# Expert up-projection bias moved from a matmul into the Gelu activation, with bias columns carried beside the W1 weights, a new weight-buffer depth, and tokens fetched and transposed one slot ahead

A Trainium2 kernel in raw Bass, reviewed for correctness before it was run.

## The reference

~~~python
import numpy as np
import jax
import jax.numpy as jnp
def _softmax(x, axis=-1):
    return jax.nn.softmax(x, axis=axis)
def _gelu(x):
    return jax.nn.gelu(x, approximate=True)
def _silu(x):
    return jax.nn.silu(x)
def _sigmoid(x):
    return jax.nn.sigmoid(x)
def _layernorm(x, axis=-1, eps=1e-05):
    m = jnp.mean(x, axis=axis, keepdims=True)
    v = jnp.var(x, axis=axis, keepdims=True)
    return (x - m) / jnp.sqrt(v + eps)
def _scatter_add(tgt, idx, src, axis=0):
    return tgt.at[idx].add(src)
def _segment_sum(src, seg, n):
    return jax.ops.segment_sum(src, seg, n)
kernel_name = 'mk_adaln_ffn_d1_seqx_r8_e84202'
def setup_inputs(seed: int=0):
    np.random.seed(seed)
    _w = jnp.asarray
    def _rec_inputs():
        import jax
        import jax.numpy as jnp
        _rk = jax.random.key(seed)
        x = 7.22e-05 + 1 * jax.random.normal(jax.random.fold_in(_rk, 1), (32, 128, 128), jnp.float32)
        _lenS = 128 - jax.random.randint(jax.random.fold_in(_rk, 7), (32,), 0, max(1, 128 // 4) + 1, jnp.int32)
        _lenS2 = 128 - jax.random.randint(jax.random.fold_in(_rk, 8), (32,), 0, max(1, 128 // 4) + 1, jnp.int32)
        cond_512 = 0.0061147 + 1.02565 * jax.random.normal(jax.random.fold_in(_rk, 11), (32, 64), jnp.float32)
        return (x, cond_512)
    x, cond_512 = _rec_inputs()
    def _L0_cond_setup():
        import jax, jax.numpy as jnp
        import numpy as np
        import math
        HEAD_NUM = 16
        EPS = 1e-08
        def modulated_linear(x, s, aff_w, aff_b, w, b):
            style = s @ aff_w.T + aff_b
            w_mod = w[None, :, :] * style[:, None, :]
            demod = jax.lax.rsqrt(jnp.sum(w_mod * w_mod, axis=2) + EPS)
            w_mod = w_mod * demod[:, :, None]
            return jnp.einsum('bni,boi->bno', x, w_mod) + b
        key = jax.random.key(seed)
        ks = jax.random.split(key, 6)
        B, N, F, S = (8, 128, 128, 64)
        return {'x': jax.random.normal(ks[0], (B, N, F), dtype=jnp.float32), 's': jax.random.normal(ks[1], (B, S), dtype=jnp.float32), 'k_aff_w': jax.random.normal(ks[2], (F, S), dtype=jnp.float32) * 0.02, 'k_aff_b': jnp.ones((F,), dtype=jnp.float32), 'k_w': jax.random.normal(ks[3], (F, F), dtype=jnp.float32) * 0.02, 'k_b': jnp.zeros((F,), dtype=jnp.float32), 'o_aff_w': jax.random.normal(ks[4], (F, S), dtype=jnp.float32) * 0.02, 'o_aff_b': jnp.ones((F,), dtype=jnp.float32), 'o_w': jax.random.normal(ks[5], (F, F), dtype=jnp.float32) * 0.02, 'o_b': jnp.zeros((F,), dtype=jnp.float32)}
    _L0_cond_all = _L0_cond_setup()
    _L0_cond_in = {k: v for k, v in _L0_cond_all.items() if k in ('k_aff_w', 'k_aff_b', 'k_w', 'k_b', 'o_aff_w', 'o_aff_b', 'o_w', 'o_b')}
    del _L0_cond_all
    def _L0_ffn_setup():
        import jax, jax.numpy as jnp
        import numpy as np
        E = 8
        TOP_K = 2
        H = 128
        F = 512
        LN_EPS = 1e-12
        key = jax.random.key(seed)
        ks = jax.random.split(key, 9)
        s = lambda k, shape, scale: jax.random.normal(k, shape, dtype=jnp.float32) * scale
        return {'hidden_states': s(ks[0], (4, 256, H), 1.0), 'Wr': s(ks[1], (E, H), 0.02), 'br': jnp.zeros((E,), jnp.float32), 'W1': s(ks[2], (E, F, H), 0.02), 'b1': jnp.zeros((E, F), jnp.float32), 'W2': s(ks[3], (E, H, F), 0.02), 'b2': jnp.zeros((E, H), jnp.float32), 'ln_w': jnp.ones((H,), jnp.float32), 'ln_b': jnp.zeros((H,), jnp.float32)}
    _L0_ffn_all = _L0_ffn_setup()
    _L0_ffn_in = {k: v for k, v in _L0_ffn_all.items() if k in ('Wr', 'br', 'W1', 'b1', 'W2', 'b2', 'ln_w', 'ln_b')}
    del _L0_ffn_all
    return {'x': x, 'cond_512': cond_512, 'L0_cond_k_aff_w': _L0_cond_in['k_aff_w'], 'L0_cond_k_aff_b': _L0_cond_in['k_aff_b'], 'L0_cond_k_w': _L0_cond_in['k_w'], 'L0_cond_k_b': _L0_cond_in['k_b'], 'L0_cond_o_aff_w': _L0_cond_in['o_aff_w'], 'L0_cond_o_aff_b': _L0_cond_in['o_aff_b'], 'L0_cond_o_w': _L0_cond_in['o_w'], 'L0_cond_o_b': _L0_cond_in['o_b'], 'L0_ffn_Wr': _L0_ffn_in['Wr'], 'L0_ffn_br': _L0_ffn_in['br'], 'L0_ffn_W1': _L0_ffn_in['W1'], 'L0_ffn_b1': _L0_ffn_in['b1'], 'L0_ffn_W2': _L0_ffn_in['W2'], 'L0_ffn_b2': _L0_ffn_in['b2'], 'L0_ffn_ln_w': _L0_ffn_in['ln_w'], 'L0_ffn_ln_b': _L0_ffn_in['ln_b']}
def reference(x, cond_512, L0_cond_k_aff_w, L0_cond_k_aff_b, L0_cond_k_w, L0_cond_k_b, L0_cond_o_aff_w, L0_cond_o_aff_b, L0_cond_o_w, L0_cond_o_b, L0_ffn_Wr, L0_ffn_br, L0_ffn_W1, L0_ffn_b1, L0_ffn_W2, L0_ffn_b2, L0_ffn_ln_w, L0_ffn_ln_b):
    import jax
    import jax.numpy as jnp
    def _L0_cond_ref(x, s, k_aff_w, k_aff_b, k_w, k_b, o_aff_w, o_aff_b, o_w, o_b):
        import jax, jax.numpy as jnp
        import numpy as np
        import math
        HEAD_NUM = 16
        EPS = 1e-08
        def modulated_linear(x, s, aff_w, aff_b, w, b):
            style = s @ aff_w.T + aff_b
            w_mod = w[None, :, :] * style[:, None, :]
            demod = jax.lax.rsqrt(jnp.sum(w_mod * w_mod, axis=2) + EPS)
            w_mod = w_mod * demod[:, :, None]
            return jnp.einsum('bni,boi->bno', x, w_mod) + b
        B, N, F = x.shape
        H = HEAD_NUM
        D = F // H
        kx = modulated_linear(x, s, k_aff_w, k_aff_b, k_w, k_b)
        kx = kx.reshape(B, N, H, D)
        q = k = v = kx
        scores = jnp.einsum('bnhd,bnjd->bnhj', q, k) / math.sqrt(D)
        A = jax.nn.softmax(scores, axis=-1)
        out = jnp.einsum('bnhj,bnjd->bnhd', A, v).reshape(B, N, F)
        out = modulated_linear(out, s, o_aff_w, o_aff_b, o_w, o_b)
        return out
    def _L0_ffn_ref(hidden_states, Wr, br, W1, b1, W2, b2, ln_w, ln_b):
        import jax, jax.numpy as jnp
        import numpy as np
        E = 8
        TOP_K = 2
        H = 128
        F = 512
        LN_EPS = 1e-12
        bsz, seqlen, h = hidden_states.shape
        x = hidden_states.reshape(-1, h)
        logits = x @ Wr.T + br
        topk_vals, topk_idx = jax.lax.top_k(logits, TOP_K)
        topk_w = jax.nn.softmax(topk_vals, axis=-1)
        out = jnp.zeros_like(x)
        for e in range(E):
            cw = jnp.sum(topk_w * (topk_idx == e), axis=-1)
            y = jax.nn.gelu(x @ W1[e].T + b1[e], approximate=False) @ W2[e].T + b2[e]
            out = out + cw[:, None] * y
        z = out + x
        mu = jnp.mean(z, axis=-1, keepdims=True)
        var = jnp.mean(jnp.square(z - mu), axis=-1, keepdims=True)
        z = (z - mu) * jax.lax.rsqrt(var + LN_EPS) * ln_w + ln_b
        return z.reshape(bsz, seqlen, h)
    x = x + _L0_ffn_ref(_L0_cond_ref(x, cond_512, L0_cond_k_aff_w, L0_cond_k_aff_b, L0_cond_k_w, L0_cond_k_b, L0_cond_o_aff_w, L0_cond_o_aff_b, L0_cond_o_w, L0_cond_o_b), L0_ffn_Wr, L0_ffn_br, L0_ffn_W1, L0_ffn_b1, L0_ffn_W2, L0_ffn_b2, L0_ffn_ln_w, L0_ffn_ln_b)
    return x
_drawn_inputs = setup_inputs
def setup_inputs(seed=0):
    import zlib
    import numpy as np
    out = dict(_drawn_inputs(seed))
    spreads = {'L0_cond_k_aff_b': (1.0, 0.2),
     'L0_cond_k_b': (0.0, 0.1),
     'L0_cond_o_aff_b': (1.0, 0.2),
     'L0_cond_o_b': (0.0, 0.1),
     'L0_ffn_br': (0.0, 0.1),
     'L0_ffn_b1': (0.0, 0.454),
     'L0_ffn_b2': (0.0, 0.1),
     'L0_ffn_ln_w': (1.0, 0.2),
     'L0_ffn_ln_b': (0.0, 0.1)}
    factors = {}
    for name, (base, spread) in spreads.items():
        noise = np.random.default_rng([zlib.crc32(name.encode()), seed]).standard_normal(out[name].shape)
        drawn = base * np.exp(spread * noise) if base else spread * noise
        out[name] = jnp.asarray(drawn.astype(out[name].dtype))
    for name, factor in factors.items():
        out[name] = (out[name] * factor).astype(out[name].dtype)
    return out
~~~

## The kernel before

This version passed the check below.

Parts that the change does not touch are left out, as marked.

~~~python
import math
from contextlib import ExitStack
import concourse.bass as bass
from concourse import mybir
class Chain:
    def __init__(self, engine, sem):
        self.engine, self.sem, self.n = engine, sem, 0
    def __call__(self, ins):
        self.n += 1
        ins.then_inc(self.sem, 1)
        self.engine.wait_ge(self.sem, self.n)
def adaln_ffn(nc, x, cond, k_aff_w, k_aff_b, k_w, k_b, o_aff_w, o_aff_b, o_w, o_b, Wr, br, W1, b1, W2, b2,
              ln_w, ln_b, out):
    f32, i32, u32, bf16 = mybir.dt.float32, mybir.dt.int32, mybir.dt.uint32, mybir.dt.bfloat16
    ALU, ACT, AX = mybir.AluOpType, mybir.ActivationFunctionType, mybir.AxisListType
    B, N, F = x.shape
    S = cond.shape[1]
    E, FF = W1.shape[0], W1.shape[1]
    Q = FF // 128
    H = 16
    D = F // H
    J = 4
    C = B // J
    R = H // 2 + 1
    GROUPS = (3, 3, 2)
    G, GC = len(GROUPS), max(GROUPS)
    FIRST = [sum(GROUPS[:g]) for g in range(G)]
    TOP = 2
    KS = [TOP * J * n + E - 1 for n in GROUPS]
    K = max(KS)
    SLOT0 = [sum(KS[:g]) for g in range(G)]
    TURN = 12
    LAG = 14
    STORE = 8
    GT = GC * J
    RESULT = 2
    NX = 8
    NB = 4
    DEMOD_EPS, LN_EPS = 1e-8, 1e-12
    SCALE = 1.0 / math.sqrt(D)
    xs = [nc.dram_tensor(f"xs{p}", (E * GT * 128, F), f32, kind="Internal").ap() for p in range(2)]
    ys = [nc.dram_tensor(f"ys{g}", (KS[g] * 128, F), f32, kind="Internal").ap() for g in range(G)]
    w1s = nc.dram_tensor("w1s", (E * F, FF), f32, kind="Internal").ap()
    b12d = nc.dram_tensor("b12d", (E, 3, FF + F), bf16, kind="Internal").ap()
    with ExitStack() as ctx:
        def sb(name, shape, dt=f32):
            return ctx.enter_context(nc.sbuf_tensor(name, shape, dt))
        def pb(name):
            return ctx.enter_context(nc.psum_tensor(name, [128, 512], f32))
        def sem(name):
            return ctx.enter_context(nc.semaphore(name))
# ... lines 52 to 56 left out
        before = sb("before", [128, 128], bf16)
        ones_b = sb("ones_b", [128, 128], bf16)
        iota_e = sb("iota_e", [128, E])
        full = sb("full", [128, GC * J])
# ... lines 61 to 63 left out
        kwT, owT = sb("kwT", [F, F]), sb("owT", [F, F])
        cols = sb("cols", [F, 4])
        wrT = sb("wrT", [F, E])
        affT, condT = sb("affT", [S, 2, F]), sb("condT", [S, B])
        style, style2, dsum, dtmp, demod = (sb(n, [F, 2, B]) for n in ("style", "style2", "dsum", "dtmp", "demod"))
        w2T = sb("w2T", [128, E, Q, F])
        FB = FF + F
        P = 3
        b12p = sb("b12p", [128, E, 2, 128], bf16)
        q_rows = sb("q_rows", [128, Q, 128], bf16)
        xall, zall = sb("xall", [128, B, F]), sb("zall", [128, B, F])
        w01 = sb("w01", [128, B, TOP])
        xT, kT, oT, zT = (sb(n, [F, J, N]) for n in ("xT", "kT", "oT", "zT"))
        kk = sb("kk", [128, 2, J, 2, F])
        prod = sb("prod", [128, J, R, F])
        S2 = sb("S2", [128, J, R, 2, H])
        SF = sb("SF", [128, J, H, H])
# ... lines 81 to 84 left out
        raw = av[:, :, :, :].rearrange("p j h f -> p (j h f)")
        w1 = raw[:, 0:E * FF].rearrange("p (e q h) -> p e q h", e=E, q=Q)
        w2 = raw[:, E * FF:2 * E * FF].rearrange("p (e f) -> p e f", e=E)
        lg, top, topf = sb("lg", [128, J, E]), sb("top", [128, J, 8]), sb("topf", [128, J, 8])
        topi = sb("topi", [128, J, 8], u32)
# ... lines 90 to 104 left out
        begun = sb("begun", [1, K, E])
        nbeg, sexp = sb("nbeg", [1, K]), sb("sexp", [1, K])
        opened = sb("opened", [1, K, E])
        open_at, tile_no, tile_x = (sb(n, [1, K]) for n in ("open_at", "tile_no", "tile_x"))
        slot_exp = sb("slot_exp", [1, sum(KS)], i32)
        slot_tile = sb("slot_tile", [1, sum(KS)], i32)
        big = sb("big", [128, max((NX + 2 * STORE) * F, E * FF + 5 * FB // 2)])
        xg = big[:, 0:NX * F].rearrange("p (k f) -> p k f", k=NX)
        yb = big[:, NX * F:(NX + 2 * STORE) * F].rearrange("p (u k f) -> p u k f", u=2, k=STORE)
        w1T = big[:, 0:E * FF].rearrange("p (e f) -> p e f", e=E)
        b12 = big[0:E, E * FF:E * FF + FB]
        b12s = (big[0:E, E * FF + FB:E * FF + FB + 3 * FB // 2].bitcast(bf16)
                .rearrange("e (a f) -> e a f", a=3))
        b12r = prod[0:E, 0, :, :].rearrange("e r f -> e (r f)")
        b12r = [b12r[:, n * FB:(n + 1) * FB] for n in range(1)] + [prod[0:E, 1, 0:FB // F].rearrange("e r f -> e (r f)")]
        xgT = sb("xgT", [F, 2, 128])
        w1b = sb("w1b", [F, NB, FF])
        h = sb("h", [128, 2, Q, 128])
        yg = sb("yg", [128, 2, TOP, J, F])
        zeros = yg[:, :, :, :, :].rearrange("p a b c f -> p (a b c f)")
        acc = sb("acc", [128, J, F])
        stats = sb("stats", [128, J, 6])
        mv = sb("mv", [128, J, 2])
# ... lines 128 to 130 left out
        kaw, oaw = res[:, 1, 0, 0:S], res[:, 1, 1, 0:S]
        pX, pO, pZ, pR, pG, pY = (pb(n) for n in ("pX", "pO", "pZ", "pR", "pG", "pY"))
        pH = [pb("pH0"), pb("pH1")]
        pxg, py = pG[:, 0:128], pY[:, 0:F]
        plg = pR[:, 0:J * E].rearrange("p (j e) -> p j e", e=E)
        prank = pR[:, 32:32 + J * E].rearrange("p (j e) -> p j e", e=E)
        pcount = pR[:, 64:64 + E]
        def tiles(p):
            return p[:, :].rearrange("p (j n) -> p j n", j=J)
        names = ["w_in", "bias_in", "b12_kept", "b12_placed", "w12_in", "w1_stored", "zero_set", "const0", "const1",
                 "wt_ps", "wt_ready", "b12_split", "style_ps", "style_ready", "dsum_ps", "std_ready", "demod_ready",
                 "wT_ps", "wT_ready",
                 "xT_ps", "xT_ready", "kT_ps", "kT_ready", "k_ps", "kk_ready", "s_ready", "dup_ready", "sf_ready",
                 "dif_ready", "prob_ready", "av_ready", "o_ps", "oT_ready", "z_ps", "zT_ready", "zt_ps", "z_ready",
                 "lg_ps", "gap_ready", "eg_ready", "picked_ready", "rank_ps", "placed", "aimed", "slots_ready", "rows_ready",
                 "xg_ps", "xgT_ready", "h_ps", "h_ready", "y_ps", "y_ready",
                 "acc_used", "cen_ready", "fin_ready",
                 "dve_chain",]
# ... lines 149 to 151 left out
        scattered = [sem(f"scattered{n}") for n in range(2)]
        xg_in = [sem(f"xg_in{n}") for n in range(NX)]
        w1b_in = [sem(f"w1b_in{n}") for n in range(NB)]
        y_stored = [sem(f"y_stored{n}") for n in range(2)]
        gathered = [sem(f"gathered{n}") for n in range(2)]
# ... lines 157 to 159 left out
        for g in range(G):
            after = [place0[-1] + KS[g - 1]] if g else []
            place0.append(max(after + [(FIRST[g] + GROUPS[g]) * TURN + LAG]))
        TURNS = -(-(place0[-1] + KS[-1]) // TURN)
# ... lines 164 to 173 left out
        LATE = range(FIRST[-1], C)
# ... lines 175 to 181 left out
        def stores(g):
            return sum(-(-k // STORE) for k in KS[:g + 1])
        with nc.Block() as block:
            @block.sync
            def _(sp):
                def load(dst, src, done):
                    sp.dma_start(dst, src).then_inc(done, 16)
                def load_x(c0, c1, done):
                    load(xall[:, c0 * J:c1 * J], x[c0 * J:c1 * J].rearrange("b n f -> n b f"), done)
                load(kw, k_w, s["w_in"])
                load(ow, o_w, s["w_in"])
                load(kaw, k_aff_w, s["w_in"])
                load(oaw, o_aff_w, s["w_in"])
                load(cond_sb[:, :], cond, s["w_in"])
                load(wr[:, :], Wr, s["w_in"])
                for n, v in enumerate((k_aff_b, k_b, o_aff_b, o_b)):
                    load(rows[n:n + 1, :], v.unsqueeze(0), s["w_in"])
                load(w1, W1.rearrange("e (q f) h -> f e q h", q=Q), s["w12_in"])
                load(w2, W2.rearrange("e h f -> h e f"), s["w12_in"])
                load_x(1, C, x_in[1])
                load(br_sb[:, :], br.unsqueeze(0), s["bias_in"])
                load(b12[:, 0:FF], b1, s["bias_in"])
                load(b12[:, FF:FF + F], b2, s["bias_in"])
                load(lnw[:, :], ln_w.unsqueeze(0).broadcast_to([128, F]), s["bias_in"])
                load(lnb[:, :], ln_b.unsqueeze(0).broadcast_to([128, F]), s["bias_in"])
                sp.wait_ge(s["zero_set"], 1)
                width = 2 * TOP * J * F
                for p in range(2):
                    xz = xs[p].rearrange("(p r) f -> p (r f)", p=128)
                    for n in range(0, E * GT * F, width):
                        load(xz[:, n:n + width], zeros, zeroed[p])
                sp.wait_ge(s["b12_split"], 1)
                load(b12d, b12s, s["b12_kept"])
                sp.wait_ge(s["b12_kept"], 16)
                for q in range(Q):
                    load(b12p[P * q:P * q + P, :, 0], b12d[:, :, 128 * q:128 * q + 128].rearrange("e a f -> a e f"),
                         s["b12_placed"])
                load(b12p[0:P, :, 1], b12d[:, :, FF:FB].rearrange("e a f -> a e f"), s["b12_placed"])
                sp.wait_ge(s["wT_ready"], 2 * E)
                load(w1s.rearrange("(e h) f -> h e f", h=F), w1T, s["w1_stored"])
                sp.wait_ge(s["w1_stored"], 16)
                sp.wait_ge(s["b12_placed"], 16 * (Q + 1))
                for g in range(G):
                    sp.wait_ge(s["slots_ready"], g + 1)
                    for n in range(SLOT0[g], SLOT0[g] + KS[g]):
                        expert = sp.value_load(slot_exp[0:1, n:n + 1], min_val=0, max_val=E - 1)
                        if n >= NB:
                            sp.wait_ge(s["h_ps"], n - NB + 1)
                        load(w1b[:, n % NB], w1s[bass.ds(expert * F, F), :], w1b_in[n % NB])
                        tile = sp.value_load(slot_tile[0:1, n:n + 1], min_val=0, max_val=E * GT - 1)
                        if n >= NX:
                            sp.wait_ge(s["xg_ps"], n - NX + 1)
                        if n == SLOT0[g]:
                            sp.wait_ge(scattered[g % 2], 16 * TOP * J * sum(GROUPS[g % 2:g + 1:2]))
                        load(xg[:, n % NX], xs[g % 2][bass.ds(tile * 128, 128), :], xg_in[n % NX])
                for c in LATE:
                    sp.wait_ge(s["fin_ready"], c + 1)
                    load(out[c * J:c * J + J].rearrange("b n f -> n b f"), res[:, c % 2], late_done[c % 2])
                for c in range(C):
                    sp.wait_ge(*chunk_stored(c))
            @block.gpsimd
            def _(pool):
                GP = nc.gpsimd
                GP.memset(ident[:, :], 0.0)
                GP.memset(before[:, :], 1.0)
                GP.memset(ones_b[:, :], 1.0)
                GP.memset(ones[:, :], 1.0)
                GP.memset(q_rows[:, :, :], 1.0)
                GP.memset(lower[:, :, :], 1.0)
                GP.memset(b12p[:, :, :, :], 0.0)
                GP.memset(zeros, 0.0).then_inc(s["zero_set"], 1)
                GP.iota(iota_e[:, :], [[1, E]], base=0, channel_multiplier=0, allow_small_or_imprecise_dtypes=True)
                GP.iota(region[:, :], [[GT * 128, E]], base=0, channel_multiplier=0,
                        allow_small_or_imprecise_dtypes=True)
                GP.iota(full[:, :], [[128, GC * J]], base=0, channel_multiplier=0, allow_small_or_imprecise_dtypes=True)
                GP.iota(slotno[:, :], [[1, K]], base=0, channel_multiplier=0,
                       allow_small_or_imprecise_dtypes=True).then_inc(s["const0"], 1)
                pool.wait_ge(s["const0"], 1)
                GP.affine_select(out=ident[:, :], in_=ident[:, :], compare_op=ALU.not_equal, fill=1.0, base=0,
                                pattern=[[-1, 128]], channel_multiplier=1)
                GP.affine_select(out=q_rows[:, :, :], in_=q_rows[:, :, :], compare_op=ALU.is_ge, fill=0.0, base=0,
                                 pattern=[[-P, Q], [0, 128]], channel_multiplier=1).then_inc(s["const0"], 1)
                pool.wait_ge(s["const0"], 2)
                GP.affine_select(out=q_rows[:, :, :], in_=q_rows[:, :, :], compare_op=ALU.is_gt, fill=0.0, base=P,
                                 pattern=[[P, Q], [0, 128]], channel_multiplier=-1)
                GP.affine_select(out=before[:, :], in_=before[:, :], compare_op=ALU.is_gt, fill=0.0, base=0,
                                pattern=[[1, 128]], channel_multiplier=-1)
                GP.affine_select(out=lower[:, :, :], in_=lower[:, :, :], compare_op=ALU.is_gt, fill=0.0, base=0,
                                pattern=[[1, E], [-1, E]], channel_multiplier=0).then_inc(s["const1"], 1)
                pool.wait_ge(s["bias_in"], 16 * 5)
                def scatter(c):
                    g, a = group_of(c)
                    pool.wait_ge(s["aimed"], c + 1)
                    pool.wait_ge(s["z_ready"], c + 1)
                    if a == 0:
                        pool.wait_ge(zeroed[g % 2], 16 * -(-E * GT // (2 * TOP * J)))
                    if a == 0 and g >= 2:
                        pool.wait_ge(s["xg_ps"], SLOT0[g - 1])
                    for t in range(TOP):
                        for j in range(J):
                            index = bass.IndirectOffsetOnAxis(ap=row_x[:, c, t, j:j + 1], axis=0)
                            GP.indirect_dma_start(xs[g % 2], index, zall[:, c * J + j, :], None
                                                 ).then_inc(scattered[g % 2], 16)
                def gather(c):
                    g, a = group_of(c)
                    if c == 0:
                        pool.wait_ge(zeroed[1], 16 * -(-E * GT // (2 * TOP * J)))
                    if a == 0:
                        pool.wait_ge(s["rows_ready"], g + 1)
                        for u in range(2):
                            pool.wait_ge(y_stored[u], 16 * ((stores(g) + 1 - u) // 2))
                    if c >= 2:
                        pool.wait_ge(s["acc_used"], c - 1)
                    for t in range(TOP):
                        for j in range(J):
# ... lines 297 to 299 left out
                def store_out(c):
                    pool.wait_ge(s["fin_ready"], c + 1)
                    pool.dma_start(out[c * J:c * J + J].rearrange("b n f -> n b f"), res[:, c % 2]
                                   ).then_inc(out_done[c % 2], 16)
# ... lines 304 to 311 left out
            def _(act):
                A = nc.scalar
                act.dma_start(xall[:, 0:J], x[0:J].rearrange("b n f -> n b f")).then_inc(x_in[0], 16)
                def per_batch(c, dst, src, scales, which, bias, done):
                    for j in range(J):
                        b = c * J + j
# ... lines 318 to 332 left out
                def mirror(c):
                    act.wait_ge(s["s_ready"], c + 1)
                    A.copy(S2[:, :, 1:R, 1], S2[:, :, 1:R, 0]).then_inc(s["dup_ready"], 1)
                    A.copy(SF[:, :, 0:R], S2[:, :, :, 0])
# ... lines 337 to 358 left out
                def store_results(g, k):
                    if (k + 1) % STORE and k + 1 != KS[g]:
                        return
                    k0 = k - k % STORE
                    m = stores(g - 1) + k // STORE
                    act.wait_ge(s["y_ready"], SLOT0[g] + k + 1)
                    act.dma_start(ys[g].rearrange("(k t) f -> t k f", t=128)[:, k0:k + 1],
                                  yb[:, m % 2, 0:k - k0 + 1]).then_inc(y_stored[m % 2], 16)
                def tokens_in(n):
                    act.wait_ge(s["xg_ps"], n + 1)
                    if n >= 2:
                        act.wait_ge(s["h_ps"], n - 1)
                    A.copy(xgT[:, n % 2], pxg).then_inc(s["xgT_ready"], 1)
                def results_out(g, k):
                    n, m = SLOT0[g] + k, stores(g - 1) + k // STORE
                    act.wait_ge(s["y_ps"], n + 1)
                    if m >= 2:
                        act.wait_ge(y_stored[m % 2], 16 * (m // 2))
                    A.copy(yb[:, m % 2, k % STORE], py).then_inc(s["y_ready"], 1)
                def slot(g, k):
                    n = SLOT0[g] + k
                    if k == 0:
                        tokens_in(n)
                    act.wait_ge(s["h_ps"], n + 1)
                    if n >= 2:
                        act.wait_ge(s["y_ps"], n - 1)
                    A.activation(h[:, n % 2].rearrange("p q t -> p (q t)"), pH[n % 2][:, :], ACT.Gelu
                                 ).then_inc(s["h_ready"], 1)
                    if k + 1 < KS[g]:
                        tokens_in(n + 1)
                    if k:
                        results_out(g, k - 1)
                        store_results(g, k - 1)
                    if k + 1 == KS[g]:
                        results_out(g, k)
                        store_results(g, k)
                def expert_weights(e):
                    for n, dst in enumerate((w1T[:, e], w2T[:, e].rearrange("f q h -> f (q h)"))):
                        act.wait_ge(s["wT_ps"], 2 * e + n + 1)
                        A.copy(dst, pH[n][:, :]).then_inc(s["wT_ready"], 1)
                act.wait_ge(s["style_ready"], 1)
                style_tokens(0)
                act.wait_ge(s["style_ready"], 2)
                A.activation(dtmp[:, :, :], dsum[:, :, :], ACT.Sqrt).then_inc(s["std_ready"], 1)
                expert_weights(0)
                act.wait_ge(s["demod_ready"], 1)
                demod_keys(0)
                expert_weights(1)
# ... lines 407 to 447 left out
            def _(dve):
                V = nc.vector
                link = Chain(dve, s["dve_chain"])
                dve.wait_ge(s["wt_ps"], 1)
                V.tensor_copy(kwT[:, :], pX[:, 0:128])
                V.tensor_copy(owT[:, :], pX[:, 128:256])
                V.tensor_copy(cols[:, :], pX[:, 256:260])
                V.tensor_copy(wrT[:, :], pX[:, 264:264 + E])
                V.tensor_copy(affT[:, :, :], pG[0:S, 0:256].rearrange("s (a f) -> s a f", a=2))
                V.tensor_copy(condT[:, :], pG[0:S, 256:256 + B]).then_inc(s["wt_ready"], 1)
                dve.wait_ge(s["wt_ready"], 1)
                V.tensor_tensor(out=kwT2, in0=kwT[:, :], in1=kwT[:, :], op=ALU.mult)
                V.tensor_tensor(out=owT2, in0=owT[:, :], in1=owT[:, :], op=ALU.mult)
                dve.wait_ge(s["style_ps"], 1)
                V.tensor_tensor(out=style[:, 0], in0=pO[:, 0:B], in1=cols[:, 0:1].broadcast_to([F, B]), op=ALU.add)
                link(V.tensor_tensor(out=style[:, 1], in0=pO[:, B:2 * B], in1=cols[:, 2:3].broadcast_to([F, B]),
                                     op=ALU.add))
                V.tensor_tensor(out=style2[:, :, :], in0=style[:, :, :], in1=style[:, :, :], op=ALU.mult
                                ).then_inc(s["style_ready"], 1)
                dve.wait_ge(s["dsum_ps"], 1)
                V.tensor_scalar(out=dsum[:, :, :], in0=pZ[:, 0:2 * B].rearrange("p (a b) -> p a b", a=2),
                                scalar1=DEMOD_EPS, scalar2=None, op0=ALU.add).then_inc(s["style_ready"], 1)
                dve.wait_ge(s["std_ready"], 1)
                def rsqrt(out_, v, sd, t):
                    link(V.reciprocal(sd, sd))
# ... lines 473 to 475 left out
                    return V.tensor_tensor(out=out_, in0=t, in1=sd, op=ALU.mult)
                rsqrt(demod[:, :, :], dsum[:, :, :], dtmp[:, :, :], style2[:, :, :]).then_inc(s["demod_ready"], 1)
                def window(half, j0, nj, dist):
                    whole = kk[:, :, :, :, :]
                    return bass.AP(tensor=whole.tensor, offset=kk[:, half, j0].offset,
                                   ap=[list(whole.ap[0]), [2 * F, nj], [D, dist], [1, F]])
                def scores(c):
                    dve.wait_ge(s["kk_ready"], c + 1)
                    link(V.tensor_tensor(out=prod[:, :, :, :], in0=kk[:, c % 2, :, 0:1].broadcast_to([128, J, R, F]),
                                         in1=window(c % 2, 0, J, R), op=ALU.mult))
                    V.tensor_reduce(out=S2[:, :, :, 0],
                                    in_=prod[:, :, :, :].rearrange("p j r (h d) -> p j r h d", d=D), axis=AX.X,
                                    op=ALU.add).then_inc(s["s_ready"], 1)
                def split_biases():
                    dve.wait_ge(s["bias_in"], 16 * 5)
                    dve.wait_ge(s["s_ready"], 1)
                    link(V.tensor_copy(b12s[:, 0], b12))
                    link(V.tensor_tensor(out=b12r[0], in0=b12, in1=b12s[:, 0], op=ALU.subtract))
                    link(V.tensor_copy(b12s[:, 1], b12r[0]))
                    link(V.tensor_tensor(out=b12r[1], in0=b12r[0], in1=b12s[:, 1], op=ALU.subtract))
                    V.tensor_copy(b12s[:, 2], b12r[1]).then_inc(s["b12_split"], 1)
                    dve.wait_ge(s["b12_split"], 1)
                def less_max(c):
                    dve.wait_ge(s["sf_ready"], c + 1)
                    link(V.tensor_reduce(out=mx[:, :, :], in_=SF[:, :, :, :].rearrange("p j s h -> p j h s"),
                                         axis=AX.X, op=ALU.max))
                    V.tensor_tensor(out=dif[:, :, :, :], in0=SF[:, :, :, :],
                                    in1=mx[:, :, :].unsqueeze(2).broadcast_to([128, J, H, H]), op=ALU.subtract
                                    ).then_inc(s["dif_ready"], 1)
                def normalise(c):
                    dve.wait_ge(s["prob_ready"], c + 1)
                    p = prob[:, c % 2]
                    link(V.tensor_reduce(out=rs[:, :, :], in_=p.rearrange("p j s h -> p j h s"), axis=AX.X,
# ... lines 509 to 512 left out
                def attend(c, j):
                    dve.wait_ge(s["o_ps"], J * c + j + 1)
                    p = prob[:, c % 2, j].unsqueeze(3).broadcast_to([128, H, H, D])
                    v = window(c % 2, j, 1, H)
                    v = bass.AP(tensor=v.tensor, offset=v.offset, ap=[list(v.ap[0]), [D, H], [D, H], [1, D]])
                    V.tensor_tensor(out=av[:, j].rearrange("p s (h d) -> p s h d", d=D), in0=p, in1=v, op=ALU.mult
                                    ).then_inc(s["av_ready"], 1)
                def choose(c):
                    a = group_of(c)[1]
                    dve.wait_ge(s["lg_ps"], c + 1)
                    link(V.tensor_copy(lg[:, :, :], plg))
                    for j in range(J):
# ... lines 525 to 539 left out
                def weigh(c):
                    w = w01[:, c * J:c * J + J]
                    dve.wait_ge(s["eg_ready"], c + 1)
                    link(V.tensor_scalar(out=den[:, :, :], in0=eg[:, c % 2], scalar1=1.0, scalar2=None, op0=ALU.add))
                    link(V.reciprocal(w[:, :, 0:1], den[:, :, :]))
                    V.tensor_tensor(out=w[:, :, 1:2], in0=eg[:, c % 2], in1=w[:, :, 0:1], op=ALU.mult)
                def place(c):
                    g, a = group_of(c)
                    dve.wait_ge(s["rank_ps"], c + 1)
                    if a == GROUPS[g] - 1:
                        V.tensor_copy(taken[:, :], pcount)
                    V.tensor_copy(rank[:, a], prank).then_inc(s["placed"], 1)
                    dve.wait_ge(s["placed"], c + 1)
                    link(V.tensor_tensor(out=at2[:, a], in0=rank[:, a],
                                         in1=region[:, :].unsqueeze(1).broadcast_to([128, J, E]), op=ALU.add))
# ... lines 555 to 557 left out
                    V.tensor_copy(row_x[:, c], posf[:, a]).then_inc(s["aimed"], 1)
                    dve.wait_ge(s["aimed"], c + 1)
                    if a < GROUPS[g] - 1:
                        return
# ... lines 562 to 580 left out
                    link(V.scalar_tensor_tensor(out=tile_x[:, 0:k], in0=sexp[:, 0:k], scalar=float(GT),
                                                in1=tile_no[:, 0:k], op0=ALU.mult, op1=ALU.add))
                    V.tensor_copy(slot_tile[:, SLOT0[g]:SLOT0[g] + k], tile_x[:, 0:k]).then_inc(s["slots_ready"], 1)
                    link(V.tensor_scalar(out=shift[:, :], in0=first[:, :], scalar1=128.0, scalar2=None,
                                         op0=ALU.mult))
# ... lines 586 to 596 left out
                def combine(c):
                    a = c % 2
                    dve.wait_ge(gathered[a], 16 * TOP * J * (c // 2 + 1))
                    if c:
                        dve.wait_ge(s["cen_ready"], c)
                    for t in range(TOP):
                        for j in range(J):
# ... lines 604 to 607 left out
                        if t:
                            last.then_inc(s["acc_used"], 1)
                            dve.wait_ge(s["acc_used"], c + 1)
                        else:
                            link(last)
# ... lines 613 to 631 left out
                    if c >= 2:
                        dve.wait_ge(*chunk_stored(c - 2))
                    for j in range(J):
                        last = V.tensor_scalar(out=res[:, u, j], in0=acc[:, j], scalar1=y1[:, j], scalar2=nb[:, j],
                                               op0=ALU.mult, op1=ALU.add)
                    last.then_inc(s["cen_ready"], 1)
                    dve.wait_ge(s["cen_ready"], c + 1)
                    bc = [128, J, F]
                    link(V.tensor_tensor(out=res[:, u], in0=res[:, u], in1=lnw[:, :].unsqueeze(1).broadcast_to(bc),
# ... lines 641 to 671 left out
            def _(pe):
                PE = nc.tensor
                def transpose(dst, src, n=128):
                    return PE.transpose(dst, src, ident[0:n, 0:n])
                pe.wait_ge(s["const1"], 1)
                pe.wait_ge(s["w_in"], 16 * 10)
                transpose(pX[:, 0:128], kw)
                transpose(pX[:, 128:256], ow)
# ... lines 680 to 682 left out
                transpose(pG[0:S, 128:256], oaw)
                transpose(pG[0:S, 256:256 + B], cond_sb[:, :], B).then_inc(s["wt_ps"], 1)
                pe.wait_ge(s["wt_ready"], 1)
                PE.matmul(pO[:, 0:B], affT[:, 0], condT[:, :], start=True, stop=True)
                PE.matmul(pO[:, B:2 * B], affT[:, 1], condT[:, :], start=True, stop=True).then_inc(s["style_ps"], 1)
                def tokens(c):
                    pe.wait_ge(x_in[min(c, 1)], 16)
# ... lines 690 to 718 left out
                def outputs(c):
                    pe.wait_ge(s["zT_ready"], c + 1)
                    if c == 0:
                        pe.wait_ge(s["bias_in"], 16 * 5)
                    if c:
                        pe.wait_ge(s["placed"], c)
# ... lines 725 to 731 left out
                def ranks(c):
# ... lines 733 to 743 left out
                    if a == GROUPS[g] - 1:
                        for n in range(GROUPS[g] * J):
                            last = PE.matmul(pcount, ones_b[:, :], picked[:, n // J, n % J], start=n == 0,
                                             stop=n == GROUPS[g] * J - 1)
                    last.then_inc(s["rank_ps"], 1)
                def tokens_in(g, k):
                    n = SLOT0[g] + k
                    pe.wait_ge(xg_in[n % NX], 16 * (n // NX + 1))
                    if n:
                        pe.wait_ge(s["xgT_ready"], n)
                    transpose(pxg, xg[:, n % NX]).then_inc(s["xg_ps"], 1)
                expert_of = {}
                def look_up(n):
                    expert_of[n] = pe.value_load(slot_exp[0:1, n:n + 1], min_val=0, max_val=E - 1)
                def up(n):
                    u, w, expert = n % 2, n % NB, expert_of[n]
                    pe.wait_ge(s["xgT_ready"], n + 1)
                    pe.wait_ge(w1b_in[w], 16 * (n // NB + 1))
                    if n >= 2:
                        pe.wait_ge(s["h_ready"], n - 1)
                    bias = b12p[:, :, :, :].rearrange("p e a f -> p (e a f)")
                    PE.matmul(pH[u][:, :], bias[:, bass.ds(expert * 256, 128)],
                              q_rows[:, :, :].rearrange("p q t -> p (q t)"), start=True, stop=False)
                    for q in range(Q):
                        last = PE.matmul(pH[u][:, 128 * q:128 * q + 128], w1b[:, w, 128 * q:128 * q + 128],
                                         xgT[:, u], start=False, stop=q == Q - 1)
                    last.then_inc(s["h_ps"], 1)
                def down(n):
                    u, expert = n % 2, expert_of.pop(n)
                    pe.wait_ge(s["h_ready"], n + 1)
                    if n:
                        pe.wait_ge(s["y_ready"], n)
                    w = w2T[:, :, :, :].rearrange("p e q f -> p (e q f)")
                    for q in range(Q):
                        PE.matmul(py, h[:, u, q], w[:, bass.ds(expert * (Q * F) + q * F, F)], start=q == 0, stop=False)
                    bias = b12p[0:32, :, :, :].rearrange("p e a f -> p (e a f)")
                    PE.matmul(py, ones_b[0:32, :], bias[:, bass.ds(expert * 256 + 128, F)], start=False, stop=True
                              ).then_inc(s["y_ps"], 1)
                def slot(g, k):
                    n = SLOT0[g] + k
                    if k == 0:
                        if g == 0:
                            pe.wait_ge(s["b12_placed"], 16 * (Q + 1))
                        tokens_in(g, k)
                        look_up(n)
                    up(n)
                    if k + 1 < KS[g]:
                        tokens_in(g, k + 1)
                        look_up(n + 1)
                    if k:
                        down(n - 1)
                    if k + 1 == KS[g]:
                        down(n)
                def expert_weights(e):
                    if e:
                        pe.wait_ge(s["wT_ready"], 2 * e - 1)
                    for q in range(Q):
                        last = transpose(pH[0][:, 128 * q:128 * q + 128], w1[:, e, q])
                    last.then_inc(s["wT_ps"], 1)
                    if e:
                        pe.wait_ge(s["wT_ready"], 2 * e)
                    for q in range(Q):
                        last = transpose(pH[1][:, 128 * q:128 * q + 128], w2[:, e, 128 * q:128 * q + 128])
                    last.then_inc(s["wT_ps"], 1)
                tokens(0)
                pe.wait_ge(s["style_ready"], 1)
                PE.matmul(pZ[:, 0:B], kwT2, style2[:, 0], start=True, stop=True)
                PE.matmul(pZ[:, B:2 * B], owT2, style2[:, 1], start=True, stop=True).then_inc(s["dsum_ps"], 1)
                pe.wait_ge(s["w12_in"], 32)
                expert_weights(0)
                project(0)
                expert_weights(1)
                keys(0)
                for e in range(2, E):
                    expert_weights(e)
                pe.wait_ge(s["wT_ps"], 2 * E)
                pe.sem_inc(s["o_ps"], J)
                def places(c, a, b):
                    for p in range(a * TURN // 12, b * TURN // 12):
                        for g, k in slots_at(c, p):
# ... lines 824 to 855 left out
_INS = ['x', 'cond_512', 'L0_cond_k_aff_w', 'L0_cond_k_aff_b', 'L0_cond_k_w', 'L0_cond_k_b', 'L0_cond_o_aff_w',
        'L0_cond_o_aff_b', 'L0_cond_o_w', 'L0_cond_o_b', 'L0_ffn_Wr', 'L0_ffn_br', 'L0_ffn_W1', 'L0_ffn_b1',
        'L0_ffn_W2', 'L0_ffn_b2', 'L0_ffn_ln_w', 'L0_ffn_ln_b']
def kernel(**inputs):
# ... lines 860 to 865 left out
    for name in _INS:
        a = _np.ascontiguousarray(inputs[name])
        arrays[f"in_{name}_dram"] = a
        args.append(nc.dram_tensor(f"in_{name}_dram", a.shape, _mybir.dt.from_np(a.dtype), kind="ExternalInput").ap())
    y = nc.dram_tensor("out_dram", inputs['x'].shape, _mybir.dt.float32, kind="ExternalOutput").ap()
# ... lines 871 to 874 left out
~~~

## The change

The first-layer bias of each expert no longer costs a 512-column matmul per slot. It is transposed once into four extra columns beside the transposed W1 weights, travels to SBUF with each slot's weights, and is applied as the per-partition bias of four Gelu activations. Only b2 keeps the three-part bf16 split, so `b12p`, `q_rows` and the scratch in `prod` go away. Token tiles are loaded one slot ahead of the weights and transposed before the current up-projection, and the weight ring grows from four to five buffers.

~~~diff
--- before.py
+++ after.py
@@ -33,16 +33,18 @@
     LAG = 14
     STORE = 8
     GT = GC * J
     RESULT = 2
+    AHEAD = 1
     NX = 8
-    NB = 4
+    NB = 5
+    P = 3
     DEMOD_EPS, LN_EPS = 1e-8, 1e-12
     SCALE = 1.0 / math.sqrt(D)
     xs = [nc.dram_tensor(f"xs{p}", (E * GT * 128, F), f32, kind="Internal").ap() for p in range(2)]
     ys = [nc.dram_tensor(f"ys{g}", (KS[g] * 128, F), f32, kind="Internal").ap() for g in range(G)]
-    w1s = nc.dram_tensor("w1s", (E * F, FF), f32, kind="Internal").ap()
-    b12d = nc.dram_tensor("b12d", (E, 3, FF + F), bf16, kind="Internal").ap()
+    w1s = nc.dram_tensor("w1s", (E * F, FF + Q), f32, kind="Internal").ap()
+    b2d = nc.dram_tensor("b2d", (E, P, F), bf16, kind="Internal").ap()
     with ExitStack() as ctx:
         def sb(name, shape, dt=f32):
             return ctx.enter_context(nc.sbuf_tensor(name, shape, dt))
         def pb(name):
@@ -66,12 +68,9 @@
         wrT = sb("wrT", [F, E])
         affT, condT = sb("affT", [S, 2, F]), sb("condT", [S, B])
         style, style2, dsum, dtmp, demod = (sb(n, [F, 2, B]) for n in ("style", "style2", "dsum", "dtmp", "demod"))
         w2T = sb("w2T", [128, E, Q, F])
-        FB = FF + F
-        P = 3
-        b12p = sb("b12p", [128, E, 2, 128], bf16)
-        q_rows = sb("q_rows", [128, Q, 128], bf16)
+        b2p = sb("b2p", [32, E, F], bf16)
         xall, zall = sb("xall", [128, B, F]), sb("zall", [128, B, F])
         w01 = sb("w01", [128, B, TOP])
         xT, kT, oT, zT = (sb(n, [F, J, N]) for n in ("xT", "kT", "oT", "zT"))
         kk = sb("kk", [128, 2, J, 2, F])
@@ -107,19 +106,19 @@
         opened = sb("opened", [1, K, E])
         open_at, tile_no, tile_x = (sb(n, [1, K]) for n in ("open_at", "tile_no", "tile_x"))
         slot_exp = sb("slot_exp", [1, sum(KS)], i32)
         slot_tile = sb("slot_tile", [1, sum(KS)], i32)
-        big = sb("big", [128, max((NX + 2 * STORE) * F, E * FF + 5 * FB // 2)])
+        W1B = FF + Q
+        big = sb("big", [128, max((NX + 2 * STORE) * F, E * W1B + FF + F * 9 // 2)])
         xg = big[:, 0:NX * F].rearrange("p (k f) -> p k f", k=NX)
         yb = big[:, NX * F:(NX + 2 * STORE) * F].rearrange("p (u k f) -> p u k f", u=2, k=STORE)
-        w1T = big[:, 0:E * FF].rearrange("p (e f) -> p e f", e=E)
-        b12 = big[0:E, E * FF:E * FF + FB]
-        b12s = (big[0:E, E * FF + FB:E * FF + FB + 3 * FB // 2].bitcast(bf16)
-                .rearrange("e (a f) -> e a f", a=3))
-        b12r = prod[0:E, 0, :, :].rearrange("e r f -> e (r f)")
-        b12r = [b12r[:, n * FB:(n + 1) * FB] for n in range(1)] + [prod[0:E, 1, 0:FB // F].rearrange("e r f -> e (r f)")]
+        w1T = big[:, 0:E * W1B].rearrange("p (e f) -> p e f", e=E)
+        below = big[0:E, E * W1B:E * W1B + FF + F * 9 // 2]
+        b1_sb, b2_sb = below[:, 0:FF], below[:, FF:FF + F]
+        b2s = below[:, FF + F:FF + F * 5 // 2].bitcast(bf16).rearrange("e (a f) -> e a f", a=P)
+        b2r = [below[:, FF + F * 5 // 2 + n * F:FF + F * 7 // 2 + n * F] for n in range(2)]
         xgT = sb("xgT", [F, 2, 128])
-        w1b = sb("w1b", [F, NB, FF])
+        w1b = sb("w1b", [F, NB, W1B])
         h = sb("h", [128, 2, Q, 128])
         yg = sb("yg", [128, 2, TOP, J, F])
         zeros = yg[:, :, :, :, :].rearrange("p a b c f -> p (a b c f)")
         acc = sb("acc", [128, J, F])
@@ -133,13 +132,14 @@
         pH = [pb("pH0"), pb("pH1")]
         pxg, py = pG[:, 0:128], pY[:, 0:F]
         plg = pR[:, 0:J * E].rearrange("p (j e) -> p j e", e=E)
         prank = pR[:, 32:32 + J * E].rearrange("p (j e) -> p j e", e=E)
+        pb1 = pR[:, 0:Q * E].rearrange("p (q e) -> p q e", q=Q)
         pcount = pR[:, 64:64 + E]
         def tiles(p):
             return p[:, :].rearrange("p (j n) -> p j n", j=J)
-        names = ["w_in", "bias_in", "b12_kept", "b12_placed", "w12_in", "w1_stored", "zero_set", "const0", "const1",
-                 "wt_ps", "wt_ready", "b12_split", "style_ps", "style_ready", "dsum_ps", "std_ready", "demod_ready",
+        names = ["w_in", "bias_in", "b2_kept", "b2_placed", "b1_ps", "b1_ready", "w12_in", "w1_stored", "zero_set", "const0", "const1",
+                 "wt_ps", "wt_ready", "b2_split", "style_ps", "style_ready", "dsum_ps", "std_ready", "demod_ready",
                  "wT_ps", "wT_ready",
                  "xT_ps", "xT_ready", "kT_ps", "kT_ready", "k_ps", "kk_ready", "s_ready", "dup_ready", "sf_ready",
                  "dif_ready", "prob_ready", "av_ready", "o_ps", "oT_ready", "z_ps", "zT_ready", "zt_ps", "z_ready",
                  "lg_ps", "gap_ready", "eg_ready", "picked_ready", "rank_ps", "placed", "aimed", "slots_ready", "rows_ready",
@@ -199,42 +199,45 @@
                 load(w1, W1.rearrange("e (q f) h -> f e q h", q=Q), s["w12_in"])
                 load(w2, W2.rearrange("e h f -> h e f"), s["w12_in"])
                 load_x(1, C, x_in[1])
                 load(br_sb[:, :], br.unsqueeze(0), s["bias_in"])
-                load(b12[:, 0:FF], b1, s["bias_in"])
-                load(b12[:, FF:FF + F], b2, s["bias_in"])
+                load(b1_sb, b1, s["bias_in"])
+                load(b2_sb, b2, s["bias_in"])
                 load(lnw[:, :], ln_w.unsqueeze(0).broadcast_to([128, F]), s["bias_in"])
                 load(lnb[:, :], ln_b.unsqueeze(0).broadcast_to([128, F]), s["bias_in"])
                 sp.wait_ge(s["zero_set"], 1)
                 width = 2 * TOP * J * F
                 for p in range(2):
                     xz = xs[p].rearrange("(p r) f -> p (r f)", p=128)
                     for n in range(0, E * GT * F, width):
                         load(xz[:, n:n + width], zeros, zeroed[p])
-                sp.wait_ge(s["b12_split"], 1)
-                load(b12d, b12s, s["b12_kept"])
-                sp.wait_ge(s["b12_kept"], 16)
-                for q in range(Q):
-                    load(b12p[P * q:P * q + P, :, 0], b12d[:, :, 128 * q:128 * q + 128].rearrange("e a f -> a e f"),
-                         s["b12_placed"])
-                load(b12p[0:P, :, 1], b12d[:, :, FF:FB].rearrange("e a f -> a e f"), s["b12_placed"])
+                sp.wait_ge(s["b2_split"], 1)
+                load(b2d, b2s, s["b2_kept"])
+                sp.wait_ge(s["b2_kept"], 16)
+                load(b2p[0:P, :, :], b2d.rearrange("e a f -> a e f"), s["b2_placed"])
+                sp.wait_ge(s["b1_ready"], 1)
                 sp.wait_ge(s["wT_ready"], 2 * E)
                 load(w1s.rearrange("(e h) f -> h e f", h=F), w1T, s["w1_stored"])
                 sp.wait_ge(s["w1_stored"], 16)
-                sp.wait_ge(s["b12_placed"], 16 * (Q + 1))
                 for g in range(G):
                     sp.wait_ge(s["slots_ready"], g + 1)
-                    for n in range(SLOT0[g], SLOT0[g] + KS[g]):
-                        expert = sp.value_load(slot_exp[0:1, n:n + 1], min_val=0, max_val=E - 1)
-                        if n >= NB:
-                            sp.wait_ge(s["h_ps"], n - NB + 1)
-                        load(w1b[:, n % NB], w1s[bass.ds(expert * F, F), :], w1b_in[n % NB])
+                    end = SLOT0[g] + KS[g]
+                    def load_slot_tokens(n):
                         tile = sp.value_load(slot_tile[0:1, n:n + 1], min_val=0, max_val=E * GT - 1)
                         if n >= NX:
                             sp.wait_ge(s["xg_ps"], n - NX + 1)
                         if n == SLOT0[g]:
                             sp.wait_ge(scattered[g % 2], 16 * TOP * J * sum(GROUPS[g % 2:g + 1:2]))
                         load(xg[:, n % NX], xs[g % 2][bass.ds(tile * 128, 128), :], xg_in[n % NX])
+                    for n in range(SLOT0[g], SLOT0[g] + AHEAD):
+                        load_slot_tokens(n)
+                    for n in range(SLOT0[g], end):
+                        if n + AHEAD < end:
+                            load_slot_tokens(n + AHEAD)
+                        expert = sp.value_load(slot_exp[0:1, n:n + 1], min_val=0, max_val=E - 1)
+                        if n >= NB:
+                            sp.wait_ge(s["h_ready"], n - NB + 1)
+                        load(w1b[:, n % NB], w1s[bass.ds(expert * F, F), :], w1b_in[n % NB])
                 for c in LATE:
                     sp.wait_ge(s["fin_ready"], c + 1)
                     load(out[c * J:c * J + J].rearrange("b n f -> n b f"), res[:, c % 2], late_done[c % 2])
                 for c in range(C):
@@ -245,11 +248,10 @@
                 GP.memset(ident[:, :], 0.0)
                 GP.memset(before[:, :], 1.0)
                 GP.memset(ones_b[:, :], 1.0)
                 GP.memset(ones[:, :], 1.0)
-                GP.memset(q_rows[:, :, :], 1.0)
                 GP.memset(lower[:, :, :], 1.0)
-                GP.memset(b12p[:, :, :, :], 0.0)
+                GP.memset(b2p[:, :, :], 0.0)
                 GP.memset(zeros, 0.0).then_inc(s["zero_set"], 1)
                 GP.iota(iota_e[:, :], [[1, E]], base=0, channel_multiplier=0, allow_small_or_imprecise_dtypes=True)
                 GP.iota(region[:, :], [[GT * 128, E]], base=0, channel_multiplier=0,
                         allow_small_or_imprecise_dtypes=True)
@@ -258,13 +260,8 @@
                        allow_small_or_imprecise_dtypes=True).then_inc(s["const0"], 1)
                 pool.wait_ge(s["const0"], 1)
                 GP.affine_select(out=ident[:, :], in_=ident[:, :], compare_op=ALU.not_equal, fill=1.0, base=0,
                                 pattern=[[-1, 128]], channel_multiplier=1)
-                GP.affine_select(out=q_rows[:, :, :], in_=q_rows[:, :, :], compare_op=ALU.is_ge, fill=0.0, base=0,
-                                 pattern=[[-P, Q], [0, 128]], channel_multiplier=1).then_inc(s["const0"], 1)
-                pool.wait_ge(s["const0"], 2)
-                GP.affine_select(out=q_rows[:, :, :], in_=q_rows[:, :, :], compare_op=ALU.is_gt, fill=0.0, base=P,
-                                 pattern=[[P, Q], [0, 128]], channel_multiplier=-1)
                 GP.affine_select(out=before[:, :], in_=before[:, :], compare_op=ALU.is_gt, fill=0.0, base=0,
                                 pattern=[[1, 128]], channel_multiplier=-1)
                 GP.affine_select(out=lower[:, :, :], in_=lower[:, :, :], compare_op=ALU.is_gt, fill=0.0, base=0,
                                 pattern=[[1, E], [-1, E]], channel_multiplier=0).then_inc(s["const1"], 1)
@@ -378,23 +375,25 @@
                 def slot(g, k):
                     n = SLOT0[g] + k
                     if k == 0:
                         tokens_in(n)
+                    if k + 1 < KS[g]:
+                        tokens_in(n + 1)
                     act.wait_ge(s["h_ps"], n + 1)
                     if n >= 2:
                         act.wait_ge(s["y_ps"], n - 1)
-                    A.activation(h[:, n % 2].rearrange("p q t -> p (q t)"), pH[n % 2][:, :], ACT.Gelu
-                                 ).then_inc(s["h_ready"], 1)
-                    if k + 1 < KS[g]:
-                        tokens_in(n + 1)
+                    for q in range(Q):
+                        last = A.activation(h[:, n % 2, q], pH[n % 2][:, 128 * q:128 * q + 128], ACT.Gelu,
+                                            bias=w1b[:, n % NB, FF + q:FF + q + 1])
+                    last.then_inc(s["h_ready"], 1)
                     if k:
                         results_out(g, k - 1)
                         store_results(g, k - 1)
                     if k + 1 == KS[g]:
                         results_out(g, k)
                         store_results(g, k)
                 def expert_weights(e):
-                    for n, dst in enumerate((w1T[:, e], w2T[:, e].rearrange("f q h -> f (q h)"))):
+                    for n, dst in enumerate((w1T[:, e, 0:FF], w2T[:, e].rearrange("f q h -> f (q h)"))):
                         act.wait_ge(s["wT_ps"], 2 * e + n + 1)
                         A.copy(dst, pH[n][:, :]).then_inc(s["wT_ready"], 1)
                 act.wait_ge(s["style_ready"], 1)
                 style_tokens(0)
@@ -487,15 +486,17 @@
                                     in_=prod[:, :, :, :].rearrange("p j r (h d) -> p j r h d", d=D), axis=AX.X,
                                     op=ALU.add).then_inc(s["s_ready"], 1)
                 def split_biases():
                     dve.wait_ge(s["bias_in"], 16 * 5)
-                    dve.wait_ge(s["s_ready"], 1)
-                    link(V.tensor_copy(b12s[:, 0], b12))
-                    link(V.tensor_tensor(out=b12r[0], in0=b12, in1=b12s[:, 0], op=ALU.subtract))
-                    link(V.tensor_copy(b12s[:, 1], b12r[0]))
-                    link(V.tensor_tensor(out=b12r[1], in0=b12r[0], in1=b12s[:, 1], op=ALU.subtract))
-                    V.tensor_copy(b12s[:, 2], b12r[1]).then_inc(s["b12_split"], 1)
-                    dve.wait_ge(s["b12_split"], 1)
+                    link(V.tensor_copy(b2s[:, 0], b2_sb))
+                    link(V.tensor_tensor(out=b2r[0], in0=b2_sb, in1=b2s[:, 0], op=ALU.subtract))
+                    link(V.tensor_copy(b2s[:, 1], b2r[0]))
+                    link(V.tensor_tensor(out=b2r[1], in0=b2r[0], in1=b2s[:, 1], op=ALU.subtract))
+                    V.tensor_copy(b2s[:, 2], b2r[1]).then_inc(s["b2_split"], 1)
+                    dve.wait_ge(s["b1_ps"], 1)
+                    for q in range(Q):
+                        last = V.tensor_copy(w1T[:, :, FF + q], pb1[:, q])
+                    last.then_inc(s["b1_ready"], 1)
                 def less_max(c):
                     dve.wait_ge(s["sf_ready"], c + 1)
                     link(V.tensor_reduce(out=mx[:, :, :], in_=SF[:, :, :, :].rearrange("p j s h -> p j h s"),
                                          axis=AX.X, op=ALU.max))
@@ -760,14 +761,11 @@
                     pe.wait_ge(s["xgT_ready"], n + 1)
                     pe.wait_ge(w1b_in[w], 16 * (n // NB + 1))
                     if n >= 2:
                         pe.wait_ge(s["h_ready"], n - 1)
-                    bias = b12p[:, :, :, :].rearrange("p e a f -> p (e a f)")
-                    PE.matmul(pH[u][:, :], bias[:, bass.ds(expert * 256, 128)],
-                              q_rows[:, :, :].rearrange("p q t -> p (q t)"), start=True, stop=False)
                     for q in range(Q):
                         last = PE.matmul(pH[u][:, 128 * q:128 * q + 128], w1b[:, w, 128 * q:128 * q + 128],
-                                         xgT[:, u], start=False, stop=q == Q - 1)
+                                         xgT[:, u], start=True, stop=True)
                     last.then_inc(s["h_ps"], 1)
                 def down(n):
                     u, expert = n % 2, expert_of.pop(n)
                     pe.wait_ge(s["h_ready"], n + 1)
@@ -775,21 +773,22 @@
                         pe.wait_ge(s["y_ready"], n)
                     w = w2T[:, :, :, :].rearrange("p e q f -> p (e q f)")
                     for q in range(Q):
                         PE.matmul(py, h[:, u, q], w[:, bass.ds(expert * (Q * F) + q * F, F)], start=q == 0, stop=False)
-                    bias = b12p[0:32, :, :, :].rearrange("p e a f -> p (e a f)")
-                    PE.matmul(py, ones_b[0:32, :], bias[:, bass.ds(expert * 256 + 128, F)], start=False, stop=True
+                    bias = b2p[:, :, :].rearrange("p e f -> p (e f)")
+                    PE.matmul(py, ones_b[0:32, :], bias[:, bass.ds(expert * F, F)], start=False, stop=True
                               ).then_inc(s["y_ps"], 1)
                 def slot(g, k):
                     n = SLOT0[g] + k
                     if k == 0:
                         if g == 0:
-                            pe.wait_ge(s["b12_placed"], 16 * (Q + 1))
+                            pe.wait_ge(s["b2_placed"], 16)
                         tokens_in(g, k)
                         look_up(n)
+                    if k + 1 < KS[g]:
+                        tokens_in(g, k + 1)
                     up(n)
                     if k + 1 < KS[g]:
-                        tokens_in(g, k + 1)
                         look_up(n + 1)
                     if k:
                         down(n - 1)
                     if k + 1 == KS[g]:
@@ -813,8 +812,12 @@
                 expert_weights(0)
                 project(0)
                 expert_weights(1)
                 keys(0)
+                pe.wait_ge(s["bias_in"], 16 * 5)
+                for q in range(Q):
+                    last = transpose(pb1[:, q], b1_sb[:, 128 * q:128 * q + 128], E)
+                last.then_inc(s["b1_ps"], 1)
                 for e in range(2, E):
                     expert_weights(e)
                 pe.wait_ge(s["wT_ps"], 2 * E)
                 pe.sem_inc(s["o_ps"], J)
~~~

## The check

The check is the build for the chip, then a run in the instruction-level simulator with its race detector on. The run must end, and the outputs must be finite and agree with the reference within bounds. The ways it can end:

A. it passes
B. a data race: two accesses to the same memory (SBUF, PSUM or DRAM) that nothing orders, a PSUM bank conflict among them
C. a semaphore race: a wait that different increments can meet, or an increment or clear that is not ordered with a wait and can change what the wait sees
D. deadlock or hang: instructions wait on each other for ever, whether the build finds the cycle, the simulator stops, or the run times out
E. NaN or inf turns up in an output or on the way
F. wrong values: finite, but they differ from the reference by more than the check allows
G. a read of memory that was never written or still holds another tile's data, or an access out of bounds
H. the build refuses the kernel: no space, an operand or instruction that the hardware rules do not allow, or a check of the builder such as low-precision accumulation
I. the chip stops the program with an error

## The review, before the run

**Bias layout.** `transpose(pb1[:, q], b1_sb[:, 128 * q:128 * q + 128], E)` takes [8,128] to [128,8], so `pb1[p, q, e] = b1[e, 128q+p]`. DVE copies it to `w1T[:, :, FF + q]`, [128,8] on both sides. `w1s` rows are 516 wide, as are `w1T` and `w1b`. The Gelu for quarter q reads `w1b[:, n % NB, FF + q:FF + q + 1]` against `pH[n % 2][:, 128 * q:...]`, whose partitions are f. The index matches.

**Scratch in `big`.** `w1T` ends at 8·516 = 4128. `below` is 1088 wide: b1 at 0–512, b2 at 512–640, `b2s` at 640–832 (192 fp32 = 384 bf16), and `b2r` at 832–960 and 960–1088. `big` is 5216 wide, so this fits. `xg` and `yb` end at 3072, so they overlap only `w1T`, and SP waits for `w1_stored` before the first `xg` load. Net SBUF use falls.

**w1T writers.** ACT writes columns 0:FF and DVE writes FF..FF+3; the bytes are disjoint. SP stores after `b1_ready` ≥ 1 and `wT_ready` ≥ 16, so every column is written first. The two writers interleave without mutual order, which is harmless if the detector compares exact bytes.

**pR bank.** `pb1` shares columns 0–31 with `plg`, and no explicit wait guards the first logits. The order is transitive. DVE reads `pb1` in `split_biases`. Its old `s_ready` ≥ 1 wait and its use of `prod` suggest it runs right after `scores(0)`. `outputs(0)` needs `zT_ready`, which depends on `attend(0, j)` later in DVE's queue. The call site and the bank used by `keys(0)` are not shown. This place deserves the least trust.

**Dropped waits in split_biases.** `s_ready` and the closing `b12_split` wait protected `prod`, which is no longer used. The remaining copies and subtractions are linked where one reads another. `b1_ps` comes from PE after `keys(0)` and `bias_in` ≥ 80 (five loads), neither of which needs the blocked DVE, so there is no cycle.

**w1b ring.** ACT now reads `w1b` after PE does, and SP waits `h_ready` ≥ n−NB+1, which covers both readers of slot n−5. `w1b_in[w]` ≥ 16·(n//5+1) counts correctly over 85 slots. ACT's read is ordered after the DMA through PE's `w1b_in` wait and `h_ps`.

**Token prefetch.** `load_slot_tokens` covers SLOT0[g] once, then n+1 while below `end`, so each n is loaded exactly once and never across groups. Tokens n+1 wait for `xg_ps` ≥ n−6, which PE meets in slot n−8. Weights n wait for `h_ready` ≥ n−4. Neither needs weights n.

**PE against ACT.** In slot n PE's `tokens_in(n+1)` needs `xgT_ready` ≥ n+1, given by ACT in slot n−1 (or at k = 0 by its first copy). ACT's `tokens_in(n+1)` needs `xg_ps` ≥ n+2 and `h_ps` ≥ n, both available before `up(n)`. `up(n)` needs `h_ready` ≥ n−1, and `down(n-1)` needs `h_ready` ≥ n and `y_ready` ≥ n−1. Both engines moved the step within the same slot, so no cross-slot cycle appears. `xgT`, `h`, `pG` and `pH` each keep their reuse wait.

**PSUM flags in `up`.** Four matmuls with `start=True, stop=True` write disjoint quarters. The Trainium skill's PSUM page says a starting matmul clears written bits over the bank but leaves data, so finished quarters survive. Nothing accumulates onto them.

**b2 path.** `b2d` [8,3,128] is stored, waited on, then loaded as [3,8,128]. Rows 3–31 are zero from the Pool memset, ordered by `zero_set`. PE waits `b2_placed` ≥ 16, one DMA. The dynamic slice ends at 7·128+128 = 1024, inside bounds.

**Constants.** `const0` now reaches 1; its only visible wait asks for 1. The remaining in-place selects depend only on the memsets before it.

**Numerics.** The fp32 bias enters before Gelu directly, at least as accurate as the split form.

Chances: A 0.83, B 0.06, C 0.01, D 0.03, E 0.01, F 0.02, G 0.01, H 0.02, I 0.01.

Forecast: A.

## The result

The version passed the check.

## Why

The only runs shown are two passes, the version before and the version after. No run leaves out part of the change, so what follows rests on the code. Each slip named below is not run.

**The new reader of `w1b`.** ACT now reads bias columns from the weight buffer after PE has read the weights. The reuse guard moved with it, to `sp.wait_ge(s["h_ready"], n - NB + 1)`. With `NB = 5`, the load for slot n waits until slots 0 to n−5 have finished Gelu, and slot n−5 held the same buffer. Keeping `h_ps` here would have let the DMA overwrite the bias columns while ACT read them. In the other direction, ACT sees the loaded bias through PE, which waits on `w1b_in[w]` before raising `h_ps`.

**The bias columns of `w1T`.** ACT writes `w1T[:, e, 0:FF]` and DVE writes `w1T[:, :, FF + q]`. SP waits for both, with `b1_ready` ≥ 1 and `wT_ready` ≥ 16, before it stores to `w1s`. Without the first wait the store could read columns that were never written. Store, scratch and load agree on a row width of 516.

**PSUM flags.** The bias matmul used to start each `pH` bank. The four quarter matmuls now carry `start=True, stop=True`. Had they kept `start=False`, they would have added onto earlier contents wherever the written bits were set. A later quarter's start clears bits, not data, so finished quarters stay. Gelu waits for `h_ps`, which only the last quarter raises.

**Tokens one slot ahead.** In slot n, PE's `tokens_in(g, k + 1)` now comes before `up(n)`. It needs `xgT_ready` ≥ n+1, meaning that ACT has copied tile n out of `pxg`. ACT does that copy in slot n−1, or first in the slot when k is 0. ACT's copy of tile n+1 waits for `h_ps` ≥ n, so `up(n-1)` has finished with that half of `xgT`. These conditions need neither `up(n)` nor Gelu n. The guards `k + 1 < KS[g]` on PE and ACT and `n + AHEAD < end` on SP keep the prefetch inside a group, and SP waits for `slots_ready` and `scattered` before it loads a group's first tile.

**SP order.** `load_slot_tokens` runs once per slot: the first tile before the loop, then n+1 while below `end`. Its wait `xg_ps` ≥ n−NX+1 matches the eight-deep ring, and the ring depth is unchanged.

**Scratch and b2.** `below` covers columns 4128 to 5216 of `big`. `xg` and `yb` end at 3072, and the scratch no longer lies in `prod`, so the waits that protected `prod` are not needed for it. `b2p` has 32 rows, of which the DMA fills three. The Pool memset zeroes the rest, ordered by `zero_set`, and PE waits for the single `b2_placed` DMA.

**What is not settled.** `pb1` and `plg` occupy the same 32 columns of `pR`. The order from DVE's read of `pb1` to PE's first logits runs through lines that are left out. The pass shows that the detector found nothing there; it does not show which wait orders it. Nor does it show whether the interleaved `w1T` writers are ordered or merely byte-disjoint. Whether the change is faster is not run.

## On a chip

The Trainium skill's page "ScalarE: Activation LUTs" says activations are piecewise cubics built to a per-function error budget. The same page puts about 93 ns on each [128,1] pointer operand, and each slot now has four such activations, so the gain in time is open. No chip run is shown.

## The review in hindsight

The forecast was right. The deciding step was following the new ACT read of `w1b` to its guard: "ACT now reads `w1b` after PE does, and SP waits `h_ready` ≥ n−NB+1, which covers both readers of slot n−5." Walking PE against ACT slot by slot then found no cycle in the lines shown.

Two points were left conditional. The interleaved `w1T` writes were called harmless "if the detector compares exact bytes", and the `pR` sharing rested on a guess about where `split_biases` is called. Both were marked as such, and the lines that would settle the second are left out above.

One count is slightly loose. The review said `xg_ps` ≥ n−6 is met "in slot n−8". Tile n−7 is transposed in slot n−8 unless it opens a group, in which case that happens in slot n−7. The conclusion stands either way.

## What to carry to other kernels

When a buffer gains a second reader on another engine, check that its reuse guard covers every reader. Here `h_ready` could replace `h_ps` because ACT waits for `h_ps` before the Gelu that raises `h_ready`; with no such order between the readers, the guard must cover each of them. When the matmul that opened a PSUM group is removed, check which of the remaining matmuls must now carry the start flag; here each quarter is a group of one matmul, so each carries it. When a step is hoisted ahead by one trip, check on each engine that its waits need nothing issued later in the same trip, and that the prefetch stops at group borders.
